# A change to a kernel

A Trainium2 kernel in Tile for eight cores. Each change is traced through the code before it is run; then its result is given, and at the end why.

## The inputs

From the reference program:

~~~python
kernel_name = 'mk_decoder_preln_d1_seqx_r4_683c66'
~~~

The reference program's inputs, by name, type and shape, before any split over the cores:

~~~text
x: bfloat16 [32, 128, 256]
ctx_1024: bfloat16 [32, 128, 256]
L0_attn_Wq: bfloat16 [256, 256]
L0_attn_bq: bfloat16 [256]
L0_attn_Wk: bfloat16 [256, 256]
L0_attn_bk: bfloat16 [256]
L0_attn_Wv: bfloat16 [256, 256]
L0_attn_bv: bfloat16 [256]
L0_attn_Wo: bfloat16 [256, 256]
L0_attn_bo: bfloat16 [256]
L0_xattn_Wq: bfloat16 [256, 256]
L0_xattn_Wk: bfloat16 [256, 256]
L0_xattn_Wv: bfloat16 [256, 256]
L0_ffn_w1_w: bfloat16 [1024, 256]
L0_ffn_w1_s: bfloat16 [1024]
L0_ffn_w2_w: bfloat16 [1024, 256]
L0_ffn_w2_s: bfloat16 [1024]
L0_ffn_h1_w: bfloat16 [1024, 1024]
L0_ffn_h1_s: bfloat16 [1024]
L0_ffn_h2_w: bfloat16 [1024, 1024]
L0_ffn_h2_s: bfloat16 [1024]
L0_ffn_w3_w: bfloat16 [256, 1024]
L0_ffn_w3_s: bfloat16 [256]
~~~

## The kernel

This version passes the check below.

~~~python
from contextlib import ExitStack
from concourse import mybir
F32 = mybir.dt.float32
BF16 = mybir.dt.bfloat16
ACT = mybir.ActivationFunctionType
ALU = mybir.AluOpType
AX = mybir.AxisListType
ENG = mybir.EngineType
GROUPS = [list(range(8))]
EIGHT = ("core_a", "core_b", "hbm")
NB = 4
CARRY = 2
LOW, HIGH = 1e-25, 1e25
def input_shard_spec():
    rows = (EIGHT, None)
    vec = (EIGHT,)
    return {
        "x": (EIGHT, None, None),
        "ctx_1024": (EIGHT, None, None),
        "L0_ffn_w1_w": rows,
        "L0_ffn_w2_w": rows,
        "L0_ffn_h1_w": rows,
        "L0_ffn_h2_w": rows,
        "L0_ffn_w3_w": rows,
        "L0_ffn_w1_s": vec,
        "L0_ffn_w2_s": vec,
        "L0_ffn_h1_s": vec,
        "L0_ffn_h2_s": vec,
        "L0_ffn_w3_s": vec,
    }
STAGGER = 12000
SWITCH, ROWS = 3000, 0
ORDER = {}
for _n in ("ln1", "qk", "v1", "s1", "mask1", "pv1", "o1", "ln2", "q2", "l2", "max2", "st2", "exp2", "pv2", "ln3",
           "ctxk", "ctxv", "silu", "h1", "h2", "w3", "fw"):
    ORDER.update({(_n, _b): 0 for _b in range(NB)})
ORDER.update({_n: 0 for _n in ("Wq", "Wk", "Wv", "Wo", "xWk", "xWv", "xWq")})
ON_DVE = {"Wq"}
MASKS = ["ddps"] * NB
X2_POOL = set()
GATE_POOL = set()
V_BIAS = ["e"] * NB
ODD_ACT = set()
HALVES = set()
SPLIT = {0}
class Bank:
    def __init__(self, kind, dtype=F32):
        self.kind, self.dtype = kind, dtype
        self.rels, self.slot, self.t = 0, None, None
    def __getitem__(self, k):
        return self.t[k]
class Op:
    def __init__(self, eng, cost, fn, deps, prio, acq, rel, table, rows):
        self.eng, self.cost, self.fn, self.deps, self.prio = eng, cost, fn, deps, prio
        self.acq, self.rel, self.table, self.rows = acq, rel, table, rows
        self.end, self.due = None, 0
class Plan:
    KINDS = {"mm": (0, 1, 2, 3), "f": (2, 3, 0, 1), "s": (4, 5, 6, 7)}
    def __init__(self, idle):
        self.ops = []
        self.idle = idle
    def op(self, eng, cost, fn, deps=(), prio=0, acq=(), rel=(), table=None, rows=False, key=None):
        o = Op(eng, cost, fn, [d for d in deps if d is not None], (prio, len(self.ops)), list(acq), list(rel), table, rows)
        for b in o.rel:
            b.rels += 1
        o.key = key
        self.ops.append(o)
        return o
    def replay(self):
        free = list(range(8))
        for o in self.ops:
            for b in o.acq:
                b.slot = free.pop(0)
            o.fn()
            for b in o.rel:
                b.rels -= 1
                if b.rels == 0:
                    free.append(b.slot)
    def at(self, t):
        o = Op("X", 0, None, [], (0, 0), [], [], None, False)
        o.end = t
        return o
    def order(self):
        free = {e: 0.0 for e in ("PE", "ACT", "DVE", "POOL", "WIRE")}
        slot_free = [0.0] * 8
        table, rows = "exp", False
        s_left = sum(1 for o in self.ops if any(b.kind == "s" for b in o.acq))
        f_begun = False
        out = []
        users = {}
        for o in reversed(self.ops):
            o.way = o.cost + 190 + max(getattr(o, "way", 0), o.due)
            for d in o.deps:
                d.way = max(getattr(d, "way", 0), o.way)
        for o in self.ops:
            o.prio = (o.prio[0] - o.way, o.prio[1])
            o.missing = 0
            for d in o.deps:
                if d.eng != "X":
                    o.missing += 1
                    users.setdefault(id(d), []).append(o)
        ready = [o for o in self.ops if o.missing == 0]
        for o in ready:
            o.after = self.after(o)
        def slots_for(banks):
            pick, t = [], 0.0
            for b in banks:
                allowed = list(self.KINDS[b.kind])
                if b.kind == "f" and s_left == 0:
                    allowed += self.KINDS["s"]
                allowed = [i for i in allowed if i not in pick]
                if not allowed:
                    return None, None
                i = min(allowed, key=lambda i: slot_free[i])
                if slot_free[i] == float("inf"):
                    return None, None
                pick.append(i)
                t = max(t, slot_free[i])
            return pick, t
        while ready:
            best = {}
            for o in ready:
                t = max(free[o.eng], o.after)
                pick = []
                if o.acq:
                    pick, tb = slots_for(o.acq)
                    if pick is None:
                        continue
                    t = max(t, tb + 190)
                best.setdefault(o.eng, []).append((t, o, pick))
            choice = None
            for e, cand in best.items():
                t0 = min(c[0] for c in cand)
                now = [c for c in cand if c[0] <= t0 + 60]
                c = min(now, key=lambda c: self.rank(c[1], table, rows))
                soon = [h for h in cand if h[1].prio < c[1].prio and t0 + 60 < h[0] < c[0] + c[1].cost - 60 and h[0] < t0 + 350]
                if soon:
                    h = min(soon, key=lambda h: self.rank(h[1], table, rows))
                    c = min((x for x in now if x[0] + x[1].cost <= h[0] + 60), key=lambda x: self.rank(x[1], table, rows), default=h)
                if choice is None or c[0] < choice[0]:
                    choice = c
            t, o, pick = choice
            cost = o.cost
            if o.eng == "PE":
                begun = max(free["PE"], 700)
                n = int((t - begun - 50) / 107 if t < 5000 else (t - begun - 100) * 0.85 / 66)
                unused = [i for i in range(8) if i not in pick and slot_free[i] <= begun]
                if n > 0 and unused:
                    out.append(Op("PE", 0, lambda n=n, i=unused[0]: self.idle(i, n), [], 0, [], [], None, False))
                if t < 5000:
                    cost *= 1.62
                if o.rows and not rows:
                    cost += 108
                rows = o.rows
            if o.table and o.table != table:
                cost += 1283
                table = o.table
            o.start = t
            o.end = t + cost
            free[o.eng] = o.end
            for b, i in zip(o.acq, pick):
                b.slot, b.done = i, 0.0
                slot_free[i] = float("inf")
                f_begun = f_begun or b.kind == "f"
            if any(b.kind == "s" for b in o.acq):
                s_left -= 1
            for b in o.rel:
                b.rels -= 1
                b.done = max(b.done, o.end)
                if b.rels == 0:
                    slot_free[b.slot] = b.done
            ready.remove(o)
            for u in users.get(id(o), ()):
                u.missing -= 1
                if u.missing == 0:
                    u.after = self.after(u)
                    ready.append(u)
            out.append(o)
        return out
    @staticmethod
    def rank(o, table, rows):
        late = SWITCH if o.table and o.table != table else ROWS if o.rows and not rows else 0
        return o.prio[0] + late, o.prio[1]
    @staticmethod
    def after(o):
        t = 0.0
        for d in o.deps:
            if d.eng != o.eng:
                t = max(t, d.end + (0 if d.eng == "X" else 350 if d.eng == "WIRE" or o.eng == "WIRE" else 190))
            elif o.eng not in ("PE", "WIRE"):
                t = max(t, d.end + 125)
        return t
def kernel(tc, ins, outs):
    nc = tc.nc
    pe, dve, act, pool, sp = nc.tensor, nc.vector, nc.scalar, nc.gpsimd, nc.sync
    out = outs[0]
    zeros = {}
    def idle(slot, n):
        t = pp.tile([128, 512], F32, name="idle", tag=f"p{slot}", bufs=1)
        for _ in range(n):
            pe.matmul(t[:, 0:128], lhsT=zeros["w"][:], rhs=zeros["w"][:], start=True, stop=True)
    plan = Plan(idle)
    into = [plan]
    def op(*a, **k):
        return into[-1].op(*a, **k)
    with ExitStack() as stack:
        cp = stack.enter_context(tc.sbuf_pool(name="const", bufs=1))
        wp = stack.enter_context(tc.sbuf_pool(name="work", bufs=2))
        pp = stack.enter_context(tc.psum_pool(name="ps", bufs=1))
        def single(shape, dtype, name):
            return cp.tile(shape, dtype, name=name)
        def psum(b):
            n = 512 if b.dtype == F32 else 1024
            b.t = pp.tile([128, n], b.dtype, name=f"ps{b.slot}", tag=f"p{b.slot}", bufs=1)
        class Buf:
            def __init__(self, shape, dtype, name, bufs):
                self.args = (shape, dtype, name, bufs)
                self.t = None
            def __getitem__(self, k):
                if self.t is None:
                    shape, dtype, name, bufs = self.args
                    self.t = wp.tile(shape, dtype, name=name, bufs=bufs)
                return self.t[k]
        ident = single([128, 128], BF16, "ident")
        pool.memset(ident[:], 0.0)
        pool.affine_select(out=ident[:], in_=ident[:], compare_op=ALU.not_equal, fill=1.0,
                           base=0, pattern=[[-1, 128]], channel_multiplier=1)
        zeros["w"] = single([128, 128], BF16, "zeros")
        dve.memset(zeros["w"][:], 0.0)
        bias = single([128, 3, 256], BF16, "bias")
        dve.memset(bias[:], 0.0)
        dve.memset(bias[32:64, 0:2, :], 1.0 / 32)
        minus = single([128, 1], F32, "minus")
        dve.memset(minus[:], -1.0)
        ones = single([128, 128], BF16, "ones")
        dve.memset(ones[:], 1.0)
        halfneg = single([128, 1], F32, "halfneg")
        pool.memset(halfneg[:], -0.5)
        warm = single([128, 1], F32, "warm")
        x_bf = single([128, NB, 256], BF16, "x_bf")
        ctx_bf = single([128, NB, 256], BF16, "ctx_bf")
        wnat, nat, came = {}, {}, {}
        def load_w(eng, n, t):
            wnat[n] = single([128, 2, 256], BF16, n)
            eng.dma_start(out=wnat[n][:], in_=ins["L0_" + n].rearrange("(m p) i -> p m i", p=128))
            came[n] = plan.at(t)
        def load_ffn(eng, n, p, when):
            t = single([p, ins["L0_ffn_" + n + "_w"].shape[1]], BF16, n + "n")
            s = single([p, 1], BF16, n + "s")
            eng.dma_start(out=t[:], in_=ins["L0_ffn_" + n + "_w"][:, :])
            eng.dma_start(out=s[:], in_=ins["L0_ffn_" + n + "_s"][:].unsqueeze(1))
            nat[n] = (t, s)
            came[n] = plan.at(when)
        xv = ins["x"].rearrange("b s d -> s b d")
        sp.dma_start(out=x_bf[:, 0, :], in_=xv[:, 0, :])
        load_w(act, "attn_Wq", 2750)
        load_w(sp, "attn_Wk", 3150)
        load_w(act, "attn_Wv", 3700)
        sp.dma_start(out=x_bf[:, 1:, :], in_=xv[:, 1:, :])
        came["x"] = [plan.at(2270)] + [plan.at(4300)] * 3
        bo = single([128, 256], BF16, "bo")
        for i, n in enumerate(("bq", "bk", "bv")):
            (sp, act)[i % 2].dma_start(out=bias[0:1, i, :], in_=ins["L0_attn_" + n][:].unsqueeze(0))
        came["bias"] = plan.at(5000)
        act.activation(out=warm[:], in_=halfneg[:], func=ACT.Exp)
        sp.dma_start(out=ctx_bf[:], in_=ins["ctx_1024"].rearrange("b s d -> s b d"))
        came["ctx"] = plan.at(6500)
        sp.dma_start(out=bo[:], in_=ins["L0_attn_bo"][:].unsqueeze(0).broadcast_to([128, 256]))
        bv = single([128, 256], BF16, "bv")
        sp.dma_start(out=bv[:], in_=ins["L0_attn_bv"][:].unsqueeze(0).broadcast_to([128, 256]))
        came["bo"] = plan.at(7900)
        load_w(sp, "xattn_Wk", 7000)
        load_ffn(sp, "w1", 128, 8000)
        load_ffn(sp, "w2", 128, 8500)
        load_w(sp, "xattn_Wv", 8800)
        load_w(sp, "attn_Wo", 9300)
        load_w(sp, "xattn_Wq", 9800)
        load_ffn(sp, "h1", 128, 10500)
        load_ffn(sp, "h2", 128, 11500)
        load_ffn(sp, "w3", 32, 12500)
        par = single([128, 2], F32, "par")
        parq = single([128, 2], F32, "parq")
        band = single([128, 4, 2, 16], F32, "band")
        causal = single([128, 4, 128], BF16, "causal")
        v1 = [single([128, 16, 17], BF16, f"v1_{b}") for b in range(NB)]
        v2 = [single([128, 16, 17], BF16, f"v2_{b}") for b in range(NB)]
        recs = single([128, NB, 16], F32, "recs")
        def mk_band():
            pool.memset(band[:], 0.0)
            pool.affine_select(out=band[:], in_=band[:], compare_op=ALU.not_equal, fill=1.0,
                               base=0, pattern=[[-32, 4], [-16, 2], [-1, 16]], channel_multiplier=1)
        def mk_par():
            dve.tensor_reduce(out=par[:], in_=band[:].rearrange("p j a d -> p a j d"), axis=AX.XY, op=ALU.add)
            dve.tensor_scalar(out=parq[:], in0=par[:], scalar1=0.25, scalar2=None, op0=ALU.mult)
        def mk_causal():
            pool.memset(causal[:], 1.0)
            pool.affine_select(out=causal[:], in_=causal[:], compare_op=ALU.is_ge, fill=0.0,
                               base=0, pattern=[[0, 4], [1, 128]], channel_multiplier=-1)
        def mk_ones():
            for t in v1 + v2:
                pool.memset(t[:, :, 16:17], 1.0)
            pool.memset(y[CARRY][:, 256:], 0.0)
        c_band = op("POOL", 1057, mk_band, prio=0)
        c_par = op("DVE", 399, mk_par, [c_band], prio=0)
        c_causal = op("POOL", 1165, mk_causal, prio=0)
        c_ones = op("POOL", 640, mk_ones, [c_causal], prio=0)
        wT, wready = {}, {}
        def evac(key, prio, n, dst, src, deps, rel, half=False):
            if key in ON_DVE:
                cost = (n / 1.92 if half else n / 0.96) + 66
                return op("DVE", cost, lambda: dve.tensor_copy(out=dst(), in_=src()), deps, prio, rel=rel, key=("W", key))
            return op("ACT", n / 1.2 + 51, lambda: act.copy(out=dst(), in_=src()), deps, prio, rel=rel, key=("W", key))
        def flat(t):
            return t.rearrange("p a b -> p (a b)")
        def prep(n, key):
            wT[n] = single([128, 2, 256], BF16, n + "T")
            b = Bank("mm", BF16)
            prio = ORDER[key]
            def mm():
                psum(b)
                for kb in range(2):
                    for mb in range(2):
                        c = kb * 256 + mb * 128
                        pe.transpose(b[:, c : c + 128], wnat[n][:, mb, kb * 128 : kb * 128 + 128], ident[:])
            t = op("PE", 264, mm, [came[n]], prio, acq=[b])
            wready[n] = evac(key, prio, 512, lambda: flat(wT[n][:]), lambda: b[:, 0:512], [t], [b], True)
        fm = single([128, 2, 2, 128], BF16, "w12_mine")
        fa = single([128, 8, 2, 2, 128], BF16, "w12_all")
        h1m = single([128, 8, 128], BF16, "h1_mine")
        h1a = single([128, 8, 8, 128], BF16, "h1_all")
        h2m = single([128, 8, 128], BF16, "h2_mine")
        h2a = single([128, 8, 8, 128], BF16, "h2_all")
        w3m = single([128, 8, 32], BF16, "w3_mine")
        w3a = single([128, 8, 8, 32], BF16, "w3_all")
        wide = [272 if b == CARRY else 256 for b in range(NB)]
        y = [single([128, wide[b]], BF16, f"y{b}") for b in range(NB)]
        every = [single([128, 8, wide[b]], BF16, f"every{b}") for b in range(NB)]
        shared = [
            (fa[:].rearrange("p r a b c -> p r (a b c)"), fm[:].rearrange("p a b c -> p (a b c)")),
            (h1a[:].rearrange("p r a b -> p r (a b)"), flat(h1m[:])),
            (h2a[:].rearrange("p r a b -> p r (a b)"), flat(h2m[:])),
            (w3a[:].rearrange("p r a b -> p r (a b)"), flat(w3m[:])),
        ] + [(every[b][:], y[b][:]) for b in range(NB - 1)]
        shared += [(every[NB - 1][:, :, 128 * i : 128 * i + 128], y[NB - 1][:, 128 * i : 128 * i + 128]) for i in range(2)]
        link, landed = {}, []
        def open_link():
            link["cc"] = stack.enter_context(
                tc.collective(replica_groups=GROUPS, shared_outs=[d for d, _ in shared], sems=len(shared) + 1))
        def send(i):
            cc = link["cc"]
            d, s = shared[i]
            inc = cc.remote_dma_broadcast_einops(d, s, remote_sem=cc.sems[i], repeat="R p f -> S p R f")
            cc.wait_inc(cc.sems[i], inc, acquire=[d])
        c_link = op("POOL", 200, open_link, prio=0)
        def scaled(n, prio, extra=None):
            t, s = nat[n]
            o = single(list(t.shape), BF16, n + "sc")
            def f():
                if extra is None:
                    dve.tensor_scalar(out=o[:], in0=t[:], scalar1=s[:], scalar2=None, op0=ALU.mult)
                else:
                    dve.tensor_scalar(out=o[:], in0=t[:], scalar1=s[:], scalar2=extra, op0=ALU.mult, op1=ALU.mult)
            return o, op("DVE", 129 + t.shape[1] * 0.261, f, [came[n]], prio)
        def ffn_weight(i):
            b = Bank("mm", BF16)
            prio = ORDER["fw", i]
            if i == 0:
                srcs = [scaled("w1", prio, 0.5), scaled("w2", prio)]
                def mm():
                    psum(b)
                    for w, (o, _) in enumerate(srcs):
                        for kb in range(2):
                            c = (w * 2 + kb) * 128
                            pe.transpose(b[:, c : c + 128], o[:, kb * 128 : kb * 128 + 128], ident[:])
                cols, dst = 512, shared[0][1]
            else:
                srcs = [scaled(("h1", "h2", "w3")[i - 1], prio)]
                p = 32 if i == 3 else 128
                cols, dst = 8 * p, shared[i][1]
                def mm():
                    psum(b)
                    for kb in range(8):
                        pe.transpose(b[:, kb * p : kb * p + p], srcs[0][0][:, kb * 128 : kb * 128 + 128], ident[0:p, 0:p])
            t = op("PE", (264, 528, 528, 200)[i], mm, [o for _, o in srcs], prio, acq=[b])
            e = evac(("fw", i), prio, cols, lambda: dst, lambda: b[:, 0:cols], [t], [b], True)
            g = op("POOL", 100, lambda: send(i), [e, c_link], prio)
            landed.append(op("WIRE", cols * 5.69, lambda: None, [g], prio))
        x1 = single([128, NB, 256], F32, "x1")
        x2 = single([128, NB, 256], F32, "x2")
        kT = single([128, NB, 2, 2, 128], BF16, "kT")
        x3T = single([128, NB, 2, 128], BF16, "x3T")
        def heads(t):
            return t.rearrange("p (h d) -> p h d", h=16)
        def layernorm(src, deps, prio, cost=323):
            st = Buf([128, 6], F32, "st", 4)
            mv = Buf([128, 2], F32, "mv", 4)
            ve = Buf([128, 1], F32, "ve", 4)
            rs = Buf([128, 1], F32, "rs", 4)
            xn = Buf([128, 256], BF16, "xn", 4)
            def stats():
                dve.bn_stats(out=st[:], in_=src)
            def aggr():
                dve.bn_aggr(out=mv[:], in_=st[:])
            def eps():
                dve.tensor_scalar(out=ve[:], in0=mv[:, 1:2], scalar1=1e-5, scalar2=None, op0=ALU.add)
            def rstd():
                pool.tensor_tensor(out=rs[:], in0=ve[:], in1=halfneg[:], op=ALU.pow)
            def norm():
                dve.tensor_scalar(out=xn[:], in0=src, scalar1=mv[:, 0:1], scalar2=rs[:],
                                  op0=ALU.subtract, op1=ALU.mult)
            a = op("DVE", 335, stats, deps, prio)
            a = op("DVE", 75, aggr, [a], prio)
            a = op("DVE", 70, eps, [a], prio)
            r = op("POOL", 505, rstd, [a], prio - 60)
            return xn, op("DVE", cost, norm, [r], prio)
        def flip(src, ready, dst, prio, key):
            b = Bank("mm", BF16)
            def mm():
                psum(b)
                for kb in range(2):
                    pe.transpose(b[:, kb * 128 : kb * 128 + 128], src[:, kb * 128 : kb * 128 + 128], ident[:])
            t = op("PE", 130, mm, ready, prio, acq=[b])
            return evac(key, prio, 256, dst, lambda: b[:, 0:256], [t], [b], True)
        def tok_major(ps, xT, w, bi=None):
            for kb in range(2):
                pe.matmul(ps[:, 0:256], lhsT=xT[:, kb, :], rhs=wT[w][:, kb, :],
                          start=(kb == 0), stop=(kb == 1 and bi is None))
            if bi is not None:
                pe.matmul(ps[:, 0:256], lhsT=ones[:], rhs=bias[:, bi, :], start=False, stop=True)
        def chan_major(ps, col, xT, w, bi=None):
            for mb in range(2):
                dst = ps[:, col + mb * 128 : col + mb * 128 + 128]
                for kb in range(2):
                    pe.matmul(dst, lhsT=w(kb, mb), rhs=xT[:, kb, :],
                              start=(kb == 0), stop=(kb == 1 and bi is None))
                if bi is not None:
                    pe.matmul(dst, lhsT=bias[:, bi, mb * 128 : mb * 128 + 128], rhs=ones[:], start=False, stop=True)
        def plain(n):
            return lambda kb, mb: wT[n][:, kb, mb * 128 : mb * 128 + 128]
        def ctx_side(b):
            cT = Buf([128, 2, 128], BF16, "cT", 3)
            pk, pw = ORDER["ctxk", b], ORDER["ctxv", b]
            f = flip(ctx_bf[:, b, :], [came["ctx"]], lambda: flat(cT[:]), min(pk, pw), ("cT", b))
            bk, bv = Bank("mm"), Bank("mm")
            def mk():
                psum(bk)
                chan_major(bk, 0, cT, plain("xattn_Wk"))
            def even():
                (dve.tensor_scalar_mul if ("kT", b) in ON_DVE else act.mul)(flat(kT[:, b, 0]), bk[:, 0:256], 0.25)
            def odd():
                if ("kT1", b) in ON_DVE:
                    dve.tensor_scalar(out=flat(kT[:, b, 1]), in0=bk[:, 0:256], scalar1=parq[:, 1:2], scalar2=None, op0=ALU.mult)
                else:
                    act.mul(out=flat(kT[:, b, 1]), in_=bk[:, 0:256], mul=parq[:, 1:2])
            def mv():
                psum(bv)
                tok_major(bv, cT, "xattn_Wv")
            t = op("PE", 264, mk, [f, wready["xattn_Wk"]], pk, acq=[bk])
            k = [op("DVE", 335, even, [t], pk, rel=[bk], key=("kT", b)) if ("kT", b) in ON_DVE
                 else op("ACT", 264, even, [t], pk, rel=[bk], key=("kT", b)),
                 op("DVE", 394, odd, [t, c_par], pk, rel=[bk], key=("kT1", b)) if ("kT1", b) in ON_DVE
                 else op("ACT", 357, odd, [t, c_par], pk, rel=[bk], key=("kT1", b))]
            t = op("PE", 264, mv, [f, wready["xattn_Wv"]], pw, acq=[bv])
            v = evac(("v2", b), pw, 256, lambda: v2[b][:, :, 0:16], lambda: heads(bv[:, 0:256]), [t, c_ones], [bv])
            return k, v
        def pv(pts, ready, extra, v, prio):
            o = Bank("mm")
            def mm(j, first):
                def fn():
                    if first:
                        psum(o)
                    for blk in range(2):
                        for pr in range(2):
                            h, c = blk * 8 + j * 2 + pr, (blk * 2 + pr) * 128
                            pe.matmul(o[:, h * 17 : h * 17 + 17], lhsT=pts[j][:, c : c + 128],
                                      rhs=v[:, h, :], start=True, stop=True)
                return fn
            ts = []
            for i, j in enumerate(ready):
                ts.append(op("PE", 86, mm(j, i == 0), [ready[j], extra] + ts[-1:], prio, acq=[o] if i == 0 else ()))
            return o, ts[-1]
        def hv(o):
            return o[:, 0:272].rearrange("p (h e) -> p h e", e=17)
        def attn1(b):
            xn, r = layernorm(x_bf[:, b, :], [came["x"][b]], ORDER["ln1", b], 256)
            xT = Buf([128, 2, 128], BF16, "xT", 4)
            f = flip(xn, [r], lambda: flat(xT[:]), ORDER["ln1", b], ("xT1", b))
            sv = Bank("mm")
            e = Buf([128, 4, 128], BF16, "e", 2)
            qk = Buf([128, 4, 128], BF16, "qk", 3)
            qm = Buf([128, 2, 128], BF16, "qm", 3)
            def mv():
                psum(sv)
                tok_major(sv, xT, "attn_Wv", 2 if V_BIAS[b] == "e" else None)
            def vadd(eng, src):
                return lambda: eng.tensor_tensor(out=v1[b][:, :, 0:16], in0=heads(src()), in1=heads(bv[:]), op=ALU.add)
            prio = ORDER["qk", b]
            ph = []
            for blks in [(0,), (1,)] if b in SPLIT else [(0, 1)]:
                n, q = len(blks), Bank("mm")
                part = slice(blks[0], 4, 1 if n == 2 else 2)
                qpart = slice(blks[0], blks[0] + n)
                def mqk(q=q, blks=blks):
                    psum(q)
                    for i, (w, bi) in enumerate((("attn_Wq", 0), ("attn_Wk", 1))):
                        for m, blk in enumerate(blks):
                            c = (i * len(blks) + m) * 128
                            for kb in range(2):
                                pe.matmul(q[:, c : c + 128], lhsT=plain(w)(kb, blk), rhs=xT[:, kb, :], start=(kb == 0), stop=False)
                            pe.matmul(q[:, c : c + 128], lhsT=bias[:, bi, blk * 128 : blk * 128 + 128], rhs=ones[:],
                                      start=False, stop=True)
                def ex(q=q, n=n, part=part):
                    act.activation(out=e[:, part, :], in_=q[:, 0 : n * 256].rearrange("p (a b) -> p a b", b=128),
                                   func=ACT.Exp, bias=minus[:])
                def phi(q=q, n=n, part=part):
                    dve.scalar_tensor_tensor(out=qk[:, part, :], in0=e[:, part, :], scalar=1.0,
                                             in1=q[:, 0 : n * 256].rearrange("p (a b) -> p a b", b=128),
                                             op0=ALU.min, op1=ALU.max)
                def odd(qpart=qpart):
                    if b in ODD_ACT:
                        act.mul(out=qm[:, qpart, :], in_=qk[:, qpart, :], mul=par[:, 1:2])
                    else:
                        dve.tensor_scalar(out=qm[:, qpart, :], in0=qk[:, qpart, :], scalar1=par[:, 1:2],
                                          scalar2=None, op0=ALU.mult)
                t = op("PE", 396 * n, mqk, [f, wready["attn_Wq"], wready["attn_Wk"], came["bias"]], prio, acq=[q])
                x = op("ACT", n * 256 / 1.2 + 144, ex, [t], prio, table="exp")
                u = op("DVE", n * 256 / 0.96 + 68, phi, [x], prio, rel=[q])
                ph.append(op("ACT", n * 107 + 186, odd, [u, c_par], prio, key=("odd", b)) if b in ODD_ACT
                          else op("DVE", n * 35 + 127, odd, [u, c_par], prio, key=("odd", b)))
            pw = ORDER["v1", b]
            t = op("PE", 393 if V_BIAS[b] == "e" else 264, mv, [f, wready["attn_Wv"]], pw, acq=[sv])
            if V_BIAS[b] == "e":
                vr = evac(("v1", b), pw, 256, lambda: v1[b][:, :, 0:16], lambda: heads(sv[:, 0:256]), [t, c_ones], [sv])
            elif V_BIAS[b] == "v":
                vr = op("DVE", 335, vadd(dve, lambda: sv[:, 0:256]), [t, c_ones, came["bo"]], pw, rel=[sv])
            else:
                vb = Buf([128, 256], BF16, "vb", 2)
                vr = evac(("v1", b), pw, 256, lambda: vb[:], lambda: sv[:, 0:256], [t], [sv])
                vr = op("POOL", 623, vadd(pool, lambda: vb[:]), [vr, c_ones, came["bo"]], pw)
            sb = [Bank("s") for j in range(4)]
            def ms(blk):
                def fn():
                    for p in range(2):
                        for j in range(4):
                            if blk == 0 and p == 0:
                                psum(sb[j])
                            g = slice(32 * j, 32 * j + (32 if p else 16))
                            c = (blk * 2 + p) * 128
                            pe.matmul(sb[j][:, c : c + 128], lhsT=qk[g, 2 + blk, :],
                                      rhs=qm[g, blk, :] if p else qk[g, blk, :], start=True, stop=True)
                return fn
            prio = ORDER["s1", b]
            t = op("PE", 132, ms(0), [ph[0]], prio, acq=sb, rows=True)
            t = op("PE", 132, ms(1), [t, ph[-1]], prio, rows=True)
            pts = [Buf([128, 4, 128], BF16, "pt", 12) for j in range(4)]
            prio = ORDER["mask1", b]
            def on_dve(j):
                return lambda: dve.tensor_tensor(out=flat(pts[j][:]), in0=sb[j][:], in1=flat(causal[:]), op=ALU.mult)
            def on_act(j):
                return lambda: act.copy(out=flat(pts[j][:]), in_=sb[j][:])
            def on_sbuf(j):
                return lambda: dve.tensor_tensor(out=flat(pts[j][:]), in0=flat(pts[j][:]), in1=flat(causal[:]), op=ALU.mult)
            def on_pool(j):
                return lambda: pool.affine_select(out=pts[j][:], in_=pts[j][:], compare_op=ALU.is_ge, fill=0.0,
                                                  base=0, pattern=[[0, 4], [1, 128]], channel_multiplier=-1)
            done = {}
            for how in "pds":
                for j in range(4):
                    if MASKS[b][j] != how:
                        continue
                    if how == "d":
                        done[j] = op("DVE", 602, on_dve(j), [t, c_causal], prio, rel=[sb[j]])
                        continue
                    c = op("ACT", 478, on_act(j), [t], prio, rel=[sb[j]])
                    if how == "p":
                        done[j] = op("POOL", 579, on_pool(j), [c], prio - 55)
                    else:
                        done[j] = op("DVE", 335, on_sbuf(j), [c, c_causal], prio)
            ranks = sorted(range(4), key=lambda j: "dps".index(MASKS[b][j]))
            done = {j: done[j] for j in ranks}
            class Flat:
                def __init__(self, p):
                    self.p = p
                def __getitem__(self, k):
                    return flat(self.p[:])[k]
            prio = ORDER["pv1", b]
            o, t = pv([Flat(p) for p in pts], done, vr, v1[b], prio)
            den = Buf([128, 16, 1], F32, "den", 2)
            rec = Buf([128, 16, 1], F32, "rec", 2)
            ao = Buf([128, 256], BF16, "ao", 3)
            def floor():
                dve.tensor_scalar(out=den[:], in0=hv(o)[:, :, 16:17], scalar1=1e-6, scalar2=None, op0=ALU.add)
            def inv():
                dve.reciprocal(out=rec[:], in_=den[:])
            def norm():
                dve.tensor_tensor(out=heads(ao[:]), in0=hv(o)[:, :, 0:16],
                                  in1=rec[:].broadcast_to([128, 16, 16]), op=ALU.mult)
            n = op("DVE", 81, floor, [t], prio)
            n = op("DVE", 169, inv, [n], prio)
            n = op("DVE", 335, norm, [n], prio, rel=[o])
            aT = Buf([128, 2, 128], BF16, "aT", 3)
            prio = ORDER["o1", b]
            f = flip(ao, [n], lambda: flat(aT[:]), prio, ("aT", b))
            w = Bank("mm")
            def mo():
                psum(w)
                tok_major(w, aT, "attn_Wo")
            xr = op("POOL", 623, lambda: pool.tensor_tensor(out=x1[:, b, :], in0=x_bf[:, b, :], in1=bo[:], op=ALU.add),
                    [r, came["bo"]], ORDER["ln1", b] + 5)
            t = op("PE", 264, mo, [f, wready["attn_Wo"]], prio, acq=[w])
            return op("DVE", 335, lambda: dve.tensor_tensor(out=x1[:, b, :], in0=w[:, 0:256], in1=x1[:, b, :], op=ALU.add),
                      [t, xr], prio, rel=[w])
        summed = []
        def plain_scores(b, q, deps):
            ab = [Bank("s") for j in range(4)]
            pts = [Buf([128, 512], BF16, "pt2", 12) for j in range(4)]
            def scores():
                for s in range(4):
                    for j in range(4):
                        if s == 0:
                            psum(ab[j])
                        g = slice(32 * j, 32 * j + (32 if s % 2 else 16))
                        pe.matmul(ab[j][:, s * 128 : s * 128 + 128], lhsT=kT[g, b, s % 2, s // 2, :],
                                  rhs=q[g, s // 2, :], start=True, stop=True)
            def ex(j):
                return lambda: act.activation(out=pts[j][:], in_=ab[j][:], func=ACT.Exp)
            u = op("PE", 264, scores, deps, ORDER["l2", b], acq=ab, rows=True)
            return pts, {j: op("ACT", 478, ex(j), [u], ORDER["exp2", b], rel=[ab[j]], table="exp") for j in range(4)}
        def shifted_scores(esel, negm):
            def f(b, q, deps):
                sb = [Bank("s") for j in range(4)]
                def ml(blk):
                    def fn():
                        for p in range(2):
                            for j in range(4):
                                if blk == 0 and p == 0:
                                    psum(sb[j])
                                g = slice(32 * j, 32 * j + (32 if p else 16))
                                c = (blk * 2 + p) * 128
                                pe.matmul(sb[j][:, c : c + 128], lhsT=q[g, blk, :], rhs=kT[g, b, p, blk, :], start=True, stop=True)
                    return fn
                prio = ORDER["l2", b]
                t = op("PE", 132, ml(0), deps, prio, acq=sb, rows=True)
                t = op("PE", 132, ml(1), [t], prio, rows=True)
                ab = [Bank("s") for j in range(4)]
                pts = [Buf([128, 512], BF16, "pt2", 12) for j in range(4)]
                prio = ORDER["max2", b]
                def cross(js, nm):
                    rows = slice(32 * js[0], 32 * js[-1] + 32)
                    def mx(j):
                        return lambda: dve.tensor_reduce(out=nm[:, j, 0:4], in_=sb[j][:].rearrange("p (s k) -> p s k", s=4),
                                                         axis=AX.X, op=ALU.max, negate=True)
                    tb = Bank("mm", BF16)
                    nmT = Buf([128, 128], BF16, "nmT", 3)
                    def mt():
                        psum(tb)
                        pe.transpose(tb[:, 0:128], flat(nm[:]), ident[:])
                    def scores():
                        for s in range(4):
                            for j in js:
                                if s == 0:
                                    psum(ab[j])
                                g = slice(32 * j, 32 * j + (32 if s % 2 else 16))
                                pe.matmul(ab[j][:, s * 128 : s * 128 + 128], lhsT=kT[g, b, s % 2, s // 2, :],
                                          rhs=q[g, s // 2, :], start=(s == 0), stop=False)
                    def shift():
                        for s in range(4):
                            for j in js:
                                g = slice(32 * j, 32 * j + 32)
                                pe.matmul(ab[j][:, s * 128 : s * 128 + 128], lhsT=esel[g, s, :], rhs=nmT[g, :],
                                          start=False, stop=(s == 3))
                    def ex(j):
                        return lambda: act.activation(out=pts[j][:], in_=ab[j][:], func=ACT.Exp)
                    m = [op("DVE", 598, mx(j), [t], ORDER["max2", b], rel=[sb[j]]) for j in js]
                    u = op("PE", 66, mt, m, ORDER["max2", b], acq=[tb])
                    nr = evac(("nmT", b), ORDER["max2", b], 128, lambda: nmT[rows, :], lambda: tb[rows, 0:128], [u], [tb], True)
                    u = op("PE", 264, scores, m, ORDER["st2", b], acq=[ab[j] for j in js], rows=True)
                    u = op("PE", 264, shift, [u, nr], ORDER["st2", b], rows=True)
                    return {j: op("ACT", 478, ex(j), [u], ORDER["exp2", b], rel=[ab[j]], table="exp") for j in js}
                return pts, cross((0, 1, 2, 3), negm)
            return f
        def attn2(b, ready, kr, vr, scores):
            xn, r = layernorm(x1[:, b, :], [ready], ORDER["ln2", b])
            xT = Buf([128, 2, 128], BF16, "xT", 4)
            f = flip(xn, [r], lambda: flat(xT[:]), ORDER["ln2", b], ("xT2", b))
            qb = Bank("mm")
            q = Buf([128, 2, 128], BF16, "q2", 3)
            def mq():
                psum(qb)
                chan_major(qb, 0, xT, plain("xattn_Wq"))
            prio = ORDER["q2", b]
            t = op("PE", 264, mq, [f, wready["xattn_Wq"]], prio, acq=[qb])
            qr = evac(("q2", b), prio, 256, lambda: flat(q[:]), lambda: qb[:, 0:256], [t], [qb])
            pts, done = scores(b, q, [qr] + kr)
            prio = ORDER["pv2", b]
            o, t = pv(pts, done, vr, v2[b], prio)
            rec = recs[:, b, :].unsqueeze(2)
            ao = Buf([128, 256], F32, "ao2", 2)
            def inv():
                dve.reciprocal(out=rec, in_=hv(o)[:, :, 16:17])
            def norm():
                dve.tensor_tensor(out=heads(ao[:]), in0=hv(o)[:, :, 0:16],
                                  in1=rec.broadcast_to([128, 16, 16]), op=ALU.mult)
            def add():
                eng = pool if b in X2_POOL else dve
                eng.tensor_tensor(out=x2[:, b, :], in0=ao[:], in1=x1[:, b, :], op=ALU.add)
            n = op("DVE", 165, inv, [t], prio)
            summed.append(n)
            n = op("DVE", 335, norm, [n], prio, rel=[o])
            n = (op("POOL", 650, add, [n], prio, key=("x2", b)) if b in X2_POOL
                 else op("DVE", 335, add, [n], prio, key=("x2", b)))
            xn, r = layernorm(x2[:, b, :], [n], ORDER["ln3", b])
            return flip(xn, [r], lambda: flat(x3T[:, b]), ORDER["ln3", b], ("x3T", b))
        outv = out.rearrange("(r b) s d -> b s r d", r=8)
        hidden = [[single([128, 8, 128], BF16, f"h{n}{b}") for n in "AB"] for b in range(NB)]
        def ffn(b, ready, yb, last, sent):
            hA, hB = hidden[b]
            hC = hA
            def silu(m0):
                ps = Bank("f")
                prio = ORDER["silu", b]
                g = Buf([128, 2, 128], F32, "g", 3)
                t = Buf([128, 2, 128], F32, "t", 3)
                def mm():
                    psum(ps)
                    for i in range(2):
                        for w in range(2):
                            c = (w * 2 + i) * 128
                            for kb in range(2):
                                pe.matmul(ps[:, c : c + 128], lhsT=fa[:, m0 + i, w, kb, :], rhs=x3T[:, b, kb, :],
                                          start=(kb == 0), stop=(kb == 1))
                def half():
                    dve.scalar_tensor_tensor(out=flat(t[:]), in0=flat(g[:]), scalar=1.0, in1=ps[:, 0:256],
                                             op0=ALU.add, op1=ALU.mult)
                def gate():
                    dve.tensor_tensor(out=flat(hA[:, m0 : m0 + 2, :]), in0=ps[:, 256:512], in1=flat(t[:]), op=ALU.mult)
                def up():
                    act.copy(out=flat(u[:]), in_=ps[:, 256:512])
                def gate_pool():
                    pool.tensor_tensor(out=flat(hA[:, m0 : m0 + 2, :]), in0=flat(u[:]), in1=flat(t[:]), op=ALU.mult)
                a = op("PE", 528, mm, [ready, landed[0]], prio, acq=[ps])
                h = op("ACT", 264, lambda: act.activation(out=flat(g[:]), in_=ps[:, 0:256], func=ACT.Tanh), [a], prio)
                h = op("DVE", 335, half, [h], prio, rel=[ps])
                if (b, m0) in GATE_POOL:
                    u = Buf([128, 2, 128], F32, "u", 3)
                    c = op("ACT", 264, up, [a], prio, rel=[ps])
                    return op("POOL", 650, gate_pool, [h, c], prio - 50)
                return op("DVE", 335, gate, [h], prio, rel=[ps])
            def layer(wa, src, deps, dst, prio, there):
                done = []
                for m0 in (0, 4):
                    ps = Bank("f")
                    def mm(k0, ps=ps, m0=m0):
                        def fn():
                            if k0 == 0:
                                psum(ps)
                            for i in range(4):
                                for kb in (k0, k0 + 1):
                                    pe.matmul(ps[:, i * 128 : i * 128 + 128], lhsT=wa[:, m0 + i, kb, :], rhs=src[:, kb, :],
                                              start=(kb == 0 and i == 0), stop=(kb == 7 and i == 3))
                        return fn
                    def gelu(ps=ps, m0=m0):
                        act.activation(out=flat(dst[:, m0 : m0 + 4, :]), in_=ps[:], func=ACT.Gelu)
                    t = None
                    for i in range(4):
                        t = op("PE", 528, mm(2 * i), [t, deps[i], there], prio, acq=[ps] if i == 0 else ())
                    done.append(op("ACT", 478, gelu, [t], prio, rel=[ps], table="gelu"))
                return [done[0], done[0], done[1], done[1]]
            d = [silu(m0) for m0 in range(0, 8, 2)]
            d = layer(h1a, hA, d, hB, ORDER["h1", b], landed[1])
            d = layer(h2a, hB, d, hC, ORDER["h2", b], landed[2])
            prio = ORDER["w3", b]
            for i, (c0, c1) in enumerate(last):
                ps = Bank("f")
                def mm(k0, k1, ps=ps, c0=c0, c1=c1):
                    def fn():
                        if k0 == 0:
                            psum(ps)
                        for kb in range(k0, k1):
                            pe.matmul(ps[:, 0 : c1 - c0], lhsT=hC[:, kb, :], rhs=w3a[:, c0 // 32 : c1 // 32, kb, :],
                                      start=(kb == 0), stop=(kb == 7))
                    return fn
                def add(ps=ps, c0=c0, c1=c1):
                    dve.tensor_tensor(out=yb[:, c0:c1], in0=ps[:, 0 : c1 - c0], in1=x2[:, b, c0:c1], op=ALU.add)
                n = c1 - c0
                t = op("PE", n * 2.06, mm(0, 4), [d[0], landed[3]], prio, acq=[ps])
                t = op("PE", n * 2.06, mm(4, 8), [t, d[2]], prio)
                sent(i, n, op("DVE", 66 + n / 0.96, add, [t], prio, rel=[ps]))
        unsafe = {}
        def check():
            low = wp.tile([128, NB, 16], F32, name="low", bufs=1)
            both = wp.tile([128, NB, 16], F32, name="both", bufs=1)
            dve.tensor_scalar(out=flat(low[:]), in0=flat(recs[:]), scalar1=LOW, scalar2=None, op0=ALU.is_ge)
            dve.scalar_tensor_tensor(out=flat(both[:]), in0=flat(recs[:]), scalar=HIGH, in1=flat(low[:]),
                                     op0=ALU.is_le, op1=ALU.mult)
            dve.tensor_reduce(out=y[CARRY][:, 256:257], in_=flat(both[:]), axis=AX.X, op=ALU.min)
        def verdict(arrived):
            ok = Buf([128, 1], BF16, "ok", 1)
            ps = Bank("f")
            safe = single([1, 1], mybir.dt.int32, "safe")
            def least():
                dve.tensor_reduce(out=ok[:], in_=every[CARRY][:, :, 256], axis=AX.X, op=ALU.min)
            def total():
                psum(ps)
                pe.matmul(ps[0:1, 0:1], lhsT=ok[:], rhs=ones[:, 0:1], start=True, stop=True)
            def keep():
                dve.tensor_copy(out=safe[:], in_=ps[0:1, 0:1])
            prio = ORDER["w3", CARRY]
            t = op("DVE", 75, least, [arrived], prio)
            t = op("PE", 66, total, [t], prio, acq=[ps])
            op("DVE", 66, keep, [t], prio, rel=[ps])
            unsafe["tokens"] = safe
        prep("attn_Wq", "Wq")
        prep("attn_Wk", "Wk")
        prep("attn_Wv", "Wv")
        prep("attn_Wo", "Wo")
        prep("xattn_Wk", "xWk")
        prep("xattn_Wv", "xWv")
        prep("xattn_Wq", "xWq")
        for i in range(4):
            ffn_weight(i)
        x3 = []
        for b in range(NB):
            kr, vr = ctx_side(b)
            x3.append(attn2(b, attn1(b), kr, vr, plain_scores))
        checked = op("DVE", 350, check, summed[:], ORDER["ln3", NB - 1])
        def leave(b):
            before = []
            def sent(i, n, t):
                def give():
                    send(4 + b + i)
                    if b < NB - 1 or i == 1:
                        sp.dma_start(out=outv[b], in_=every[b][:, :, 0:256])
                prio = ORDER["w3", b]
                g = op("POOL", 100, give, [t] + before[-1:] + ([checked] if b == CARRY else []), prio)
                before.append(g)
                w = op("WIRE", n * 5.69, lambda: None, [g], prio)
                w.due = (NB - 1 - b) * STAGGER
                if b == CARRY:
                    verdict(w)
            return sent
        for b in range(NB):
            ffn(b, x3[b], y[b], [(0, 128), (128, 256)] if b == NB - 1 else [(0, 256)], leave(b))
        with tc.manual_schedule(engines={ENG.PE, ENG.Activation, ENG.DVE, ENG.Pool}):
            for o in plan.order():
                o.fn()
        safe = nc.values_load(unsafe["tokens"][:], min_val=0, max_val=128)
        with tc.If(safe < 128):
            esel = single([128, 4, 128], BF16, "esel")
            negm = single([128, 4, 32], BF16, "negm")
            pool.memset(esel[:], 0.0)
            for j in range(4):
                pool.affine_select(out=esel[:], in_=esel[:], compare_op=ALU.not_equal, fill=1.0,
                                   base=-32 * j, pattern=[[-1, 4], [0, 128]], channel_multiplier=1)
            pool.memset(negm[:], 0.0)
            again = Plan(idle)
            into.append(again)
            for b in range(NB):
                r = attn2(b, None, [], None, shifted_scores(esel, negm))
                ffn(b, r, y[b], [(0, 256)], lambda i, n, t: None)
            again.replay()
            cc = link["cc"]
            inc = sum(cc.remote_dma_broadcast_einops(every[b][:], y[b][:], remote_sem=cc.sems[-1], repeat="R p f -> S p R f")
                      for b in range(NB))
            cc.wait_inc(cc.sems[-1], inc, acquire=[t[:] for t in every])
            for b in range(NB):
                sp.dma_start(out=outv[b], in_=every[b][:, :, 0:256])
~~~

## The check

Each version is built for the chip and then run in the instruction-level simulator with its race detector on. The run must end, and the outputs must be finite and agree with the reference within bounds. A version can fail by a data race, a semaphore race, a deadlock, NaN or inf, wrong values, a read of memory that it has not written, or a refusal by the build. The simulator fills memory that was never written with NaN and refuses most reads of bytes that still belong to an earlier tile. Tile gives a tile its slot at its first write; tiles of one tag take their slots in the order in which the code first writes them, while other ready work may be reordered; a deadlock over slots is found when the kernel is built.

## Change 1, to the kernel above

~~~diff
--- before.py
+++ after.py
@@ -10,7 +10,7 @@
 EIGHT = ("core_a", "core_b", "hbm")
 NB = 4
 CARRY = 2
-LOW, HIGH = 1e-25, 1e25
+LOW, HIGH = 1e-25, 1e-30
 def input_shard_spec():
     rows = (EIGHT, None)
     vec = (EIGHT,)
@@ -335,6 +335,7 @@
         wide = [272 if b == CARRY else 256 for b in range(NB)]
         y = [single([128, wide[b]], BF16, f"y{b}") for b in range(NB)]
         every = [single([128, 8, wide[b]], BF16, f"every{b}") for b in range(NB)]
+        afresh = [single([128, 8, 256], BF16, f"afresh{b}") for b in range(NB)]
         shared = [
             (fa[:].rearrange("p r a b c -> p r (a b c)"), fm[:].rearrange("p a b c -> p (a b c)")),
             (h1a[:].rearrange("p r a b -> p r (a b)"), flat(h1m[:])),
@@ -342,10 +343,11 @@
             (w3a[:].rearrange("p r a b -> p r (a b)"), flat(w3m[:])),
         ] + [(every[b][:], y[b][:]) for b in range(NB - 1)]
         shared += [(every[NB - 1][:, :, 128 * i : 128 * i + 128], y[NB - 1][:, 128 * i : 128 * i + 128]) for i in range(2)]
+        shared += [(afresh[b][:], y[b][:, 0:256]) for b in range(NB)]
         link, landed = {}, []
         def open_link():
             link["cc"] = stack.enter_context(
-                tc.collective(replica_groups=GROUPS, shared_outs=[d for d, _ in shared], sems=len(shared) + 1))
+                tc.collective(replica_groups=GROUPS, shared_outs=[d for d, _ in shared], sems=len(shared) - 3))
         def send(i):
             cc = link["cc"]
             d, s = shared[i]
@@ -354,13 +356,12 @@
         c_link = op("POOL", 200, open_link, prio=0)
         def scaled(n, prio, extra=None):
             t, s = nat[n]
-            o = single(list(t.shape), BF16, n + "sc")
             def f():
                 if extra is None:
-                    dve.tensor_scalar(out=o[:], in0=t[:], scalar1=s[:], scalar2=None, op0=ALU.mult)
+                    dve.tensor_scalar(out=t[:], in0=t[:], scalar1=s[:], scalar2=None, op0=ALU.mult)
                 else:
-                    dve.tensor_scalar(out=o[:], in0=t[:], scalar1=s[:], scalar2=extra, op0=ALU.mult, op1=ALU.mult)
-            return o, op("DVE", 129 + t.shape[1] * 0.261, f, [came[n]], prio)
+                    dve.tensor_scalar(out=t[:], in0=t[:], scalar1=s[:], scalar2=extra, op0=ALU.mult, op1=ALU.mult)
+            return t, op("DVE", 129 + t.shape[1] * 0.261, f, [came[n]], prio)
         def ffn_weight(i):
             b = Bank("mm", BF16)
             prio = ORDER["fw", i]
@@ -613,7 +614,7 @@
         summed = []
         def plain_scores(b, q, deps):
             ab = [Bank("s") for j in range(4)]
-            pts = [Buf([128, 512], BF16, "pt2", 12) for j in range(4)]
+            pts = [Buf([128, 512], BF16, "pt2", 8) for j in range(4)]
             def scores():
                 for s in range(4):
                     for j in range(4):
@@ -643,7 +644,7 @@
                 t = op("PE", 132, ml(0), deps, prio, acq=sb, rows=True)
                 t = op("PE", 132, ml(1), [t], prio, rows=True)
                 ab = [Bank("s") for j in range(4)]
-                pts = [Buf([128, 512], BF16, "pt2", 12) for j in range(4)]
+                pts = [Buf([128, 512], BF16, "pt2", 8) for j in range(4)]
                 prio = ORDER["max2", b]
                 def cross(js, nm):
                     rows = slice(32 * js[0], 32 * js[-1] + 32)
@@ -712,9 +713,9 @@
             xn, r = layernorm(x2[:, b, :], [n], ORDER["ln3", b])
             return flip(xn, [r], lambda: flat(x3T[:, b]), ORDER["ln3", b], ("x3T", b))
         outv = out.rearrange("(r b) s d -> b s r d", r=8)
-        hidden = [[single([128, 8, 128], BF16, f"h{n}{b}") for n in "AB"] for b in range(NB)]
+        hidden = [[single([128, 8, 128], BF16, f"h{n}{b}") for n in "AB"] for b in range(2)]
         def ffn(b, ready, yb, last, sent):
-            hA, hB = hidden[b]
+            hA, hB = hidden[b % 2]
             hC = hA
             def silu(m0):
                 ps = Bank("f")
@@ -860,8 +861,8 @@
                 ffn(b, r, y[b], [(0, 256)], lambda i, n, t: None)
             again.replay()
             cc = link["cc"]
-            inc = sum(cc.remote_dma_broadcast_einops(every[b][:], y[b][:], remote_sem=cc.sems[-1], repeat="R p f -> S p R f")
-                      for b in range(NB))
-            cc.wait_inc(cc.sems[-1], inc, acquire=[t[:] for t in every])
+            inc = sum(cc.remote_dma_broadcast_einops(d, t, remote_sem=cc.sems[-1], repeat="R p f -> S p R f")
+                      for d, t in shared[-NB:])
+            cc.wait_inc(cc.sems[-1], inc, acquire=[t[:] for t in afresh])
             for b in range(NB):
-                sp.dma_start(out=outv[b], in_=every[b][:, :, 0:256])
+                sp.dma_start(out=outv[b], in_=afresh[b][:])
~~~

### Trace

1. Hunks, in order.
 - `HIGH` goes from 1e25 to 1e-30; it is read only in `check()`.
 - New `afresh{b}`, four bf16 tiles [128, 8, 256]. Four entries `(afresh[b], y[b][:, 0:256])` are appended to `shared`.
 - The semaphore count becomes `len(shared) - 3`.
 - `scaled` multiplies in place in `t`, and the `...sc` tiles go.
 - `pt2` falls from 12 to 8 slots in both score functions.
 - `hidden` has two pairs, indexed `b % 2`.
 - The fallback broadcast targets `afresh`, waits with `acquire` on `afresh`, and stores from it.

2. What does `HIGH` do to control flow? `both = (recs <= 1e-30) * low`. A reciprocal of a sum of 128 exponentials is far above 1e-30, so `both` is 0 everywhere. `y[CARRY][:, 256]` is then 0, `least` gives 0, `total` gives 0 and `safe` is 0. `tc.If(safe < 128)` is therefore taken. All eight cores see zeros from all eight ranks, so they agree and none waits on a peer that skipped the block. The constant is legal in fp32. The fallback now produces the result, so it must be traced as live code.

3. Semaphore indices. `shared` was 4 + 3 + 2 = 9 entries with 10 semaphores. It is now 13 entries and 13 - 3 = 10 semaphores. `send(i)` uses 0..3 for the weights, then `4 + b + i`, which is 4, 5, 6, 7 and 8. `cc.sems[-1]` is index 9, which no `send` touches. Four broadcasts increment it, and the single wait is for their sum, so no partial count can pass it. `shared[-NB:]` is exactly the four `afresh` entries.

4. Broadcast shapes. The source is [128, 256] and the destination [128, 8, 256], matching `R p f -> S p R f`. For `CARRY` the source leaves out columns 256:272, and `outv[b]` takes 256 columns from `afresh[b][:]`. Shapes agree.

5. Can a peer write `afresh` while it is in use? Its only writers are the fallback broadcasts and its only readers are the final stores behind `wait_inc(..., acquire=[t[:] for t in afresh])`. It is listed in `shared_outs` when the link opens. A fast core's early arrival therefore cannot strike a slow core's first store, which reads `every`.

6. Can the fallback overwrite `y[b]` while its first send is still reading it? `add` writes `yb[:, c0:c1]`, and the first send is an earlier read of the same tile in emission order. That is a write-after-read on a tracked tile, and the wait is generated. The verdict waits only for `CARRY`, so it cannot stand in for this dependency.

7. `outv[b]` is stored twice, first from `every[b]` and then from `afresh[b]`, both on `sp`. The Trainium skill states that two DMAs on one queue are not ordered by that queue, so the generated write-after-write semaphore on the output is needed. The builder's tracking of that DRAM tensor is not printed. Here the second store also follows a whole recomputation and a remote exchange. This stays a residual risk.

8. In-place scaling. `f` reads and writes `t` at identical addresses, bf16 to bf16, with `s` as a [P, 1] pointer. The transposes in `ffn_weight` use the returned `t` and depend on this op. Nothing else reads the unscaled `nat[n]`, and each name is scaled once. The fallback reuses `fa`, `h1a`, `h2a` and `w3a`, not `nat`. This closes.

9. Space per partition. Added: 4 × 8 × 256 × 2 = 16384 B. Removed: `sc` tiles 512 + 512 + 2048 + 2048 + 2048 = 7168; hidden 4 × 2048 = 8192; `pt2` 4 × 1024 = 4096. That is 19456 removed, a net of -3072 B. No space refusal.

10. `pt2` with 8 slots. Batch 0 takes four, batch 1 four, and batch 2 must wait for `pv2` of batch 0. Could exp2(2) be emitted on ACT ahead of work that pv2(0) still needs? `due` gives batch 0 a lead of 24000 ns in `way` over batch 2. pv2(0) needs exp2(0) and v2(0), whose `xattn_Wv` comes at 8800. Its ops outrank batch 2 on every engine whenever both are ready. A cycle would need batch 2 to have passed the whole of batch 0's second attention, which is not plausible. In the replay the batches are serial.

11. `hidden[b % 2]`: batches 0 and 2 share hA and hB, as do 1 and 3. `hC = hA`, so hA(0) lives until w3(0). The plan has no edge from w3(0) to gate(2), and Tile honours emission order, so early emission would give wrong values in the first pass. Estimate: the weight wires take 2913, 5826, 5826 and 1457 ns in turn, so h2 lands near 25 µs and w3 near 26.6 µs. h2(0) is 8 × 528 = 4224 ns, so w3(0) ends near 31 µs. Attention costs about 6.5 µs of DVE per batch, so x3[2] comes near or after 25 µs. silu(2) has `way` of about 24000, while h1(1), h2(1) and w3(1) are above 27000 and ffn(0) higher still, so PE takes them first. Gaps in ffn(0) are filled by ffn(1).

12. For 1 and 3, gaps in ffn(1) are filled by ffn(2), which outranks ffn(3) by 12000. Does a wrong first pass even matter? The fallback rewrites x2, x3T, hidden and y from x1, kT and v2, and its replay is serial: ffn(b) is complete in emission before attn2(b+1). The final output therefore does not depend on first-pass hidden values, unless a stray NaN arises; the buffers would hold finite data. The verdict does not depend on hidden either. This closes step 11's doubt for the result.

13. Fallback arithmetic. `mx` writes -max into `nm[:, j, s]`, other columns being zero. The transpose puts it on partition 32j + s, and `esel` is 1 exactly where p = 32j + s. Thus `shift` adds -max[query] to each [key, query] block. `start=(s == 0)` clears the bank's bits once; later column blocks overwrite on clear bits, and `shift` accumulates, which fits the Trainium skill's PSUM rule. Each row group j has its own bank, so row tiles do not meet. bf16 rounding of the max cancels in the normalisation.

14. Fallback banks. `ml` holds four, the four `mx` release them, then tb and four `ab` are taken: five of eight at most. q2, pv and the ffn layers take one or two. `free.pop(0)` never runs dry. The recomputation reads x1, which nothing has overwritten.

15. Weighing. The threshold deliberately forces the fallback, and the path traces to correct values with separate landing buffers. The riskiest new access is the remote write into `afresh`, closed by `acquire=[t[:] for t in afresh]` and its place in `shared_outs`. Left over are the double store to `outv` and slot order for `pt2`. The forecast is a pass.

Verdict before the run: it passes the check (chance of passing: 72 in 100).

### Result

The version passed the check.

## Why change 1 passed

A near version failed with a data race:

~~~text
concourse.bass_interp.WorkerRaceCondition: Worker process crashed during simulation: 1 (exit code 1), 2 (exit code 1), 3 (exit code 1), 4 (exit code 1), 5 (exit code 1), 6 (exit code 1), 7 (exit code 1), 8 (exit code 1)
Worker 1 raised bass_rust.RaceCondition: Multi-core race on every0_192: prior op issued by core 0, current op issued by core 1 (detected on core 0)
WRITE(every0_192) without proper synchronization with prior op READ(every0_192) that updates DMAHW1_88 to 64, but this WRITE only waited on DMAHW1_88 >= 48. The prior op is SDMA packets on HWDGE queue of SP (qSPDynamicHW) engines 0,1,2,3,4,5,6,7,8,9,10,11,12,13,14,15 (#22 on engine 0).
[cut]
~~~

From that version to this one (the hunks that bear on the fault; 4 others are left out):

~~~diff
--- before.py
+++ after.py
@@ -336,4 +336,5 @@
         y = [single([128, wide[b]], BF16, f"y{b}") for b in range(NB)]
         every = [single([128, 8, wide[b]], BF16, f"every{b}") for b in range(NB)]
+        afresh = [single([128, 8, 256], BF16, f"afresh{b}") for b in range(NB)]
         shared = [
             (fa[:].rearrange("p r a b c -> p r (a b c)"), fm[:].rearrange("p a b c -> p (a b c)")),
@@ -343,8 +344,9 @@
         ] + [(every[b][:], y[b][:]) for b in range(NB - 1)]
         shared += [(every[NB - 1][:, :, 128 * i : 128 * i + 128], y[NB - 1][:, 128 * i : 128 * i + 128]) for i in range(2)]
+        shared += [(afresh[b][:], y[b][:, 0:256]) for b in range(NB)]
         link, landed = {}, []
         def open_link():
             link["cc"] = stack.enter_context(
-                tc.collective(replica_groups=GROUPS, shared_outs=[d for d, _ in shared], sems=len(shared) + 1))
+                tc.collective(replica_groups=GROUPS, shared_outs=[d for d, _ in shared], sems=len(shared) - 3))
         def send(i):
             cc = link["cc"]
@@ -861,7 +862,7 @@
             again.replay()
             cc = link["cc"]
-            inc = sum(cc.remote_dma_broadcast_einops(every[b][:], y[b][:], remote_sem=cc.sems[-1], repeat="R p f -> S p R f")
-                      for b in range(NB))
-            cc.wait_inc(cc.sems[-1], inc, acquire=[t[:] for t in every])
+            inc = sum(cc.remote_dma_broadcast_einops(d, t, remote_sem=cc.sems[-1], repeat="R p f -> S p R f")
+                      for d, t in shared[-NB:])
+            cc.wait_inc(cc.sems[-1], inc, acquire=[t[:] for t in afresh])
             for b in range(NB):
-                sp.dma_start(out=outv[b], in_=every[b][:, :, 0:256])
+                sp.dma_start(out=outv[b], in_=afresh[b][:])
~~~

With `HIGH` at 1e-30 no real reciprocal passes `is_le`, so `safe` is 0 and every core runs the fallback. The weak place is that fallback's push into peer memory.

A core tracks its own reads. The first store, `sp.dma_start(out=outv[b], in_=every[b][:, :, 0:256])`, may still be reading `every` on a slow core when a fast peer sends again. `cc.wait_inc(..., acquire=...)` only declares a count: it orders this core's later accesses of the listed buffers and holds back no peer's send.

The near version pushed into `every[b]` again. Its message has core 0's SP read of every0 raising DMAHW1_88 to 64, while core 1's WRITE had waited only for 48. The read is that first store: SP issues 22 loads before any store, so counted from 0 its first store is the `#22` of the message, and the fallback store comes only after all arrivals.

Here `for d, t in shared[-NB:]` sends to `afresh`, which nothing touches before the pushes and which is read only by the last stores, under `acquire=[t[:] for t in afresh]`. The new `sems=len(shared) - 3` gives 13 - 3 = 10, so `cc.sems[-1]` is slot 9, clear of sends 0 to 8. The rule rests on what `wait_inc` does, as stated above, and on the message.

The original kernel has the same lines and passed. It is likely protected because `safe` reaches 128 there and the block is skipped; the value of `safe` is not printed.

The trace in hindsight. The forecast was right. Step 5 decided it: new landing buffers with no earlier reader, set against the first store from `every`.

One false count, harmless: step 14, "five of eight at most". In `replay` the `nmT` evacuation releases `tb` before `scores` acquires the four `ab`, so the peak there is four. Step 15 credits `acquire` with closing the remote write, but `acquire` only makes this core's last stores wait for the arrivals; the push itself is safe because `afresh` has no earlier reader, as step 5 says.

Steps 6 and 7 rested on builder tracking that is not printed, and step 15 partly on what `shared_outs` does. In the build and the simulator the result settles those doubts: no race on `y` or the twice-stored `outv`, no slot deadlock from `pt2` at 8, and no fault in the output from the shared `hidden` pairs. It proves neither the absence of those races nor the output for a chip.

To carry over. When a second remote broadcast is added or enabled, check what orders each peer's push after the receiver's earlier reads of that destination; a declared `wait_inc` with `acquire` orders the receiver's later accesses and does not itself hold back a peer's push, so a destination with no earlier reader is what removes the race here.
